# A change to a kernel

A Trainium2 kernel in raw Bass. Each change is traced through the code before it is run; then its result is given, and at the end why.

## The inputs

From the reference program:

~~~python
kernel_name = 'mk_cond_resid_d2_seqx_r4_4d42ba'
~~~

The reference program's inputs, by name, type and shape:

~~~text
x: float32 [32, 256, 256]
cond_1024: float32 [32, 256]
L0_cond_base_up: float32 [256, 256]
L0_cond_base_down: float32 [256, 256]
L0_cond_ln_gamma: float32 [256]
L0_cond_ln_beta: float32 [256]
L0_cond_W1: float32 [256, 256]
L0_cond_bias1: float32 [256]
L0_cond_W2: float32 [256, 8192]
L0_cond_bias2: float32 [8192]
L1_cond_W: float32 [256, 512]
L1_cond_b: float32 [256]
L1_cond_alpha: float32 [256]
~~~

## The kernel

This version passes the check below.

~~~python
from contextlib import ExitStack
import concourse.bass as bass
from concourse import mybir
F32 = mybir.dt.float32
BF16 = mybir.dt.bfloat16
F16 = mybir.dt.float16
F32R = mybir.dt.float32r
ACT = mybir.ActivationFunctionType
ALU = mybir.AluOpType
AX = mybir.AxisListType
P = 128
EPS = 1e-5
GATE_BESIDE = {9: ((0, 1, "lh0"),), 10: ((0, 1, "lh1"),), 11: ((1, 1, "lh0"),), 12: ((1, 1, "lh1"),),
               13: ((0, 1, "hl0"),), 14: ((0, 1, "hl1"), (1, 1, "hl"), (0, 0, "hh")),
               15: ((0, 0, "lh"), (0, 0, "hl"), (1, 0, "hh"), (1, 0, "lh"), (1, 0, "hl0"))}
GATE_ALONE = {9: ((0, 1, "lh"), (1, 1, "lh")), 10: ((0, 1, "hl"),), 11: ((1, 1, "hl"), (0, 0, "hh")),
              12: ((1, 0, "hh"), (0, 0, "lh")), 13: ((1, 0, "lh"), (0, 0, "hl")), 14: ((1, 0, "hl"),)}
WARM_UP = 20
VARIANCE = 6
def build(nc, x, cond, base_up, base_down, gamma, beta, W1, bias1, W2, bias2, W, b, alpha, out):
    B, T, D = x.shape
    C = D // P
    R = W2.shape[1] // (4 * D)
    TB = 512 // B
    NBLK = T // TB
    TOK = B * TB
    BG = P // R
    G = B // BG
    HALF = TOK // 2
    TILE_B = P // TB
    TILES = TOK // P
    EARLY = 3 * TB // 4 - 1
    assert C == 2 and G == 2 and TILES == 4 and NBLK % 2 == 0 and NBLK >= 6
    with ExitStack() as ctx:
        def sb(name, shape, dt=F32):
            return ctx.enter_context(nc.sbuf_tensor(name, shape, dt))
        def bank(name):
            return ctx.enter_context(nc.psum_tensor(name, [P, 512], F32))
        def sem(name):
            return ctx.enter_context(nc.semaphore(name))
        pre_gate = [[bank(f"pre_gate{p}{m}") for m in range(C)] for p in range(2)]
        mlp = [bank(f"mlp{m}") for m in range(C)]
        spare = bank("spare")
        turn = bank("turn")
        ident = sb("ident", [P, P])
        mask = sb("mask", [P, TILE_B, TB])
        w_nat = sb("w_nat", [P, C, 2 * D])
        wT = sb("wT", [P, 2 * C, D])
        wh_rest = sb("wh_rest", [P, C, D])
        wh_part = sb("wh_part", [P, 3, C, D], BF16)
        down = sb("down", [P, C, D])
        up_nat = sb("up_nat", [P, C, D])
        upT = sb("upT", [P, C, D])
        down_hi, down_lo = (sb(f"down_{w}", [P, C, D], F32R) for w in ("hi", "lo"))
        up_hi, up_lo = (sb(f"up_{w}", [P, C, D], F32R) for w in ("hi", "lo"))
        wz_hi, wz_lo = (sb(f"wz_{w}", [P, C, D], F32R) for w in ("hi", "lo"))
        ones_bf = sb("ones_bf", [P, TOK], BF16)
        b_rows = sb("b_rows", [P, D])
        b_rest = sb("b_rest", [P, D])
        b_hi = sb("b_hi", [P, D], BF16)
        b_mid = sb("b_mid", [P, D], BF16)
        b_part = sb("b_part", [P, D], BF16)
        w1 = sb("w1", [P, C, D])
        w2 = sb("w2", [P, 2, 2, C, 4, P * R // 2])
        biasT = sb("biasT", [P, 4, C, R])
        w_all = sb("w_all", [P, 2, P * R])
        adapt = sb("adapt", [P, 4, C, B, R])
        a1T = sb("a1T", [P, G, D])
        b2T = sb("b2T", [P, G, D])
        cond_sb = sb("cond_sb", [B, D])
        cond_sq = sb("cond_sq", [B, D])
        cond_n = sb("cond_n", [B, D])
        stat = sb("stat", [B, 8])
        cols = sb("cols", [P, 4, C])
        leak_col = sb("leak_col", [P, C])
        condT = sb("condT", [P, C, B])
        cT = sb("cT", [P, C, B])
        hidT0 = sb("hidT0", [P, C, B])
        x_nat = sb("x_nat", [P, 2, TILES, D])
        xT = sb("xT", [P, 2, C, TOK])
        u_sb = sb("u_sb", [P, G, 2, P])
        v_sb = sb("v_sb", [P, G, 2, P])
        x_hi, x_lo = (sb(f"x_{w}", [P, C, TOK], F32R) for w in ("hi", "lo"))
        hid = sb("hid", [P, C, TOK])
        hid_hi, hid_lo = (sb(f"hid_{w}", [P, C, TOK], F32R) for w in ("hi", "lo"))
        z_hi, z_lo = (sb(f"z_{w}", [P, C, TB, B], F32R) for w in ("hi", "lo"))
        zp = sb("zp", [P, 2, C, TB, B, 2])
        h_all = sb("h_all", [P, 2, C, TB, B])
        yT = w2[:, 0, 0, 0, :, :].rearrange("p g n -> p (g n)").rearrange("p (a c t) -> p a c t", a=2, c=C)
        y_nat = w2[:, 0, 0, 1, :, :].rearrange("p g n -> p (g n)").rearrange("p (a q d) -> p a q d", a=2, q=TILES)
        gl = sb("gl", [P, C, B, 2])
        pre = [sb("pre0", [P, B, 2]), spare[:, 0:2 * B].rearrange("p (b j) -> p b j", j=2)]
        h_hi = sb("h_hi", [P, C, B], F16)
        h_lo = sb("h_lo", [P, C, B], F16)
        s_small, s_b, s_w, s_base, s_w1, s_bias2, s_x0 = (sem(n) for n in (
            "small_landed", "b_landed", "w_landed", "base_landed", "w1_landed", "bias2_landed", "cond_landed"))
        s_w2 = [[sem(f"w2_landed{j}{k}") for k in range(C)] for j in range(4)]
        s_zero = sem("zeroed")
        s_parts = sem("weight_parts_ready")
        s_ident, s_mask = sem("ident_ready"), sem("mask_ready")
        s_dve, s_act = sem("dve_chain"), sem("act_chain")
        s_prep_pe, s_prep_ev = sem("prep_matmul"), sem("prep_evacuated")
        s_wgen, s_wcopy = sem("adapters_made"), sem("adapters_copied")
        s_wturn, s_adapt = sem("adapters_turned"), sem("adapters_ready")
        s_rows_ps, s_rows = sem("adapter_rows_turned"), sem("adapter_rows_ready")
        s_pairs = sem("pairs_cleared")
        s_normed, s_cond = sem("conditioning_normed"), sem("conditioning_ready")
        s_hid0 = sem("adapter_hidden_ready")
        x_landed = [sem(f"x_landed{p}") for p in range(2)]
        y_stored = [sem(f"y_stored{p}") for p in range(2)]
        x_turned, x_copied = sem("x_turned"), sem("x_copied")
        y_turned, y_copied = sem("y_turned"), sem("y_copied")
        u_made, u_masked = sem("u_made"), sem("u_masked")
        v_made, v_masked = sem("v_made"), sem("v_masked")
        mid_made, hid_made = sem("mid_made"), sem("hid_made")
        mlp_made, z_made = sem("mlp_made"), sem("z_made")
        y_made = sem("y_made")
        last_copied = sem("last_copied")
        x_hi_made, x_lo_made = sem("x_hi_made"), sem("x_lo_made")
        hid_hi_made, hid_lo_made = sem("hid_hi_made"), sem("hid_lo_made")
        z_hi_made, z_lo_made = sem("z_hi_made"), sem("z_lo_made")
        gate_in, gate_out = sem("gate_in"), sem("gate_out")
        pre_made = sem("pre_made")
        hi_made, h_made, lo_made = sem("hi_made"), sem("h_made"), sem("lo_made")
        leaked = sem("leaked")
        def wait(eng, s, value):
            if not isinstance(value, int) or value > 0:
                eng.wait_ge(s, value)
        def landed(n, p):
            return 8 * TILES * (n - p) + 16 * TILES
        def each_block(eng, body, peeled=2):
            for n in (0, 1):
                body(n, n, 0, n + 2 < NBLK, True, n >= 1)
            with eng.Fori(1, (NBLK - peeled) // 2) as i:
                for p in range(2):
                    body(2 * i + p, p, i, True, True, True)
            for n in range(NBLK - peeled, NBLK):
                body(n, n % 2, n // 2, n + 2 < NBLK, n + 1 < NBLK, True)
        block = ctx.enter_context(nc.Block())
        @block.sync
        def _(sp):
            def load_x(n, p):
                for q in range(TILES):
                    sp.dma_start(x_nat[:, p, q, :],
                                 x[q * TILE_B:(q + 1) * TILE_B, bass.ds(n * TB, TB), :]
                                 ).then_inc(x_landed[p], 16)
            def store_y(n, p, half):
                for q in (2 * half, 2 * half + 1):
                    sp.dma_start(out[q * TILE_B:(q + 1) * TILE_B, bass.ds(n * TB, TB), :],
                                 y_nat[:, p, q, :]).then_inc(y_stored[p], 16)
            def load_w2(stage, piece):
                view = W2.rearrange("(k p) (t g j n) -> k t j p g n", p=P, t=2, g=4, j=2)
                for k in range(C):
                    sp.dma_start(w2[:, stage, piece, k, :, :], view[k, 1 - stage, piece]
                                 ).then_inc(s_w2[2 * stage + piece][k], 16)
            sp.dma_start(cond_sb[:, :], cond).then_inc(s_x0, 16)
            load_x(0, 0)
            for i, v in enumerate((gamma, beta, bias1, alpha)):
                sp.dma_start(cols[:, i, :], v.rearrange("(c p) -> p c", p=P),
                             allow_slow_non_contiguous=True).then_inc(s_small, 16)
            load_x(1, 1)
            load_w2(0, 0)
            load_w2(0, 1)
            load_w2(1, 0)
            load_w2(1, 1)
            def body(n, p, i, front, mid, back):
                if not isinstance(n, int) or n + 3 < NBLK:
                    sp.wait_ge(x_turned, 2 * (n + 2))
                    load_x(n + 3, 1 - p)
                if back:
                    for half in range(2):
                        wait(sp, y_copied, 4 * (n - 1) + 2 * half + 2)
                        store_y(n - 1, 1 - p, half)
            sp.wait_ge(x_turned, 2)
            load_x(2, 0)
            each_block(sp, body, peeled=4)
            sp.wait_ge(y_copied, 4 * (NBLK - 1) + 2)
            store_y(NBLK - 1, (NBLK - 1) % 2, 0)
            sp.wait_ge(last_copied, 2)
            store_y(NBLK - 1, (NBLK - 1) % 2, 1)
            for p in range(2):
                sp.wait_ge(y_stored[p], 16 * TILES * NBLK // 2)
        @block.gpsimd
        def _(pool):
            pool.memset(ident[:, :], 0.0).then_inc(s_ident, 1)
            pool.wait_ge(s_ident, 1)
            pool.affine_select(out=ident[:, :], in_=ident[:, :], compare_op=ALU.not_equal, fill=1.0,
                               base=0, pattern=[[-1, P]], channel_multiplier=1).then_inc(s_ident, 1)
            pool.dma_start(w_nat[:, :, :], W.rearrange("(c p) n -> p c n", p=P)).then_inc(s_w, 16)
            pool.dma_start(up_nat[:, :, :], base_up.rearrange("(c p) n -> p c n", p=P)).then_inc(s_base, 16)
            pool.dma_start(down[:, :, :], base_down.rearrange("(c p) n -> p c n", p=P)).then_inc(s_base, 16)
            pool.dma_start(w1[:, :, :], W1.rearrange("(c p) n -> p c n", p=P)).then_inc(s_w1, 16)
            pool.memset(mask[:, :, :], 1.0).then_inc(s_mask, 1)
            pool.wait_ge(s_mask, 1)
            for rows in (slice(0, P // 2), slice(P // 2, P)):
                pool.affine_select(out=mask[rows], in_=mask[rows], compare_op=ALU.is_ge, fill=0.0,
                                   base=0, pattern=[[-R, TILE_B], [0, TB]], channel_multiplier=1).then_inc(s_mask, 1)
            pool.wait_ge(s_mask, 3)
            for rows in (slice(0, P // 2), slice(P // 2, P)):
                pool.affine_select(out=mask[rows], in_=mask[rows], compare_op=ALU.is_ge, fill=0.0,
                                   base=R - 1, pattern=[[R, TILE_B], [0, TB]], channel_multiplier=-1).then_inc(s_mask, 1)
            pool.wait_ge(s_mask, 5)
            pool.memset(zp[:, :, :, :, :, 0].rearrange("p a c s b -> p (a c s b)"), 0.0).then_inc(s_pairs, 1)
        @block.tensor
        def _(pe):
            def turn_x(n, p, half):
                if half == 0:
                    pe.wait_ge(x_landed[p], landed(n, p))
                    wait(pe, x_copied, 4 * n)
                    wait(pe, x_hi_made, 4 * (n - 2))
                    wait(pe, y_copied, 4 * (n - 3))
                else:
                    pe.wait_ge(x_copied, 4 * n + 2)
                    wait(pe, x_hi_made, 4 * (n - 2) + 2 if not isinstance(n, int) or n >= 2 else 0)
                for c in range(C):
                    for q in range(2):
                        mm = pe.transpose(turn[:, (2 * c + q) * P:(2 * c + q + 1) * P],
                                          x_nat[:, p, 2 * half + q, c * P:(c + 1) * P], ident[:, :])
                mm.then_inc(x_turned, 1)
            def turn_y(n, p, half, bnk=turn):
                pe.wait_ge(y_made, 4 * n + 2 * half + 2)
                if half == 0:
                    pe.wait_ge(x_copied, 4 * min(n + 4, NBLK) if isinstance(n, int) else 4 * (n + 4))
                    pe.wait_ge(x_hi_made, 4 * min(n + 2, NBLK - 2) if isinstance(n, int) else 4 * (n + 2))
                elif bnk is turn:
                    pe.wait_ge(y_copied, 4 * n + 2)
                for q in range(2):
                    for c in range(C):
                        t0 = (2 * half + q) * P
                        mm = pe.transpose(bnk[:, (2 * q + c) * P:(2 * q + c + 1) * P],
                                          yT[:, p, c, t0:t0 + P], ident[:, :])
                mm.then_inc(y_turned, 1)
            def project(q, src, g, made, bnk):
                for k in range(C):
                    for j in range(2):
                        t0, b0 = (2 * g + j) * P, (2 * g + j) * TILE_B
                        mm = pe.matmul(bnk[j * P // 2:(j + 1) * P // 2, g * P:(g + 1) * P],
                                       adapt[:, q, k, b0:b0 + TILE_B, :]
                                       .rearrange("p b r -> p (b r)"),
                                       src[:, k, t0:t0 + P], start=(k == 0), stop=(k == C - 1))
                if g == G - 1:
                    mm.then_inc(made, 1)
            def project_x(n, p, g, bnk=mlp[1]):
                if g == 0:
                    pe.wait_ge(x_copied, 4 * (n + 1))
                    if bnk is not spare:
                        pe.wait_ge(z_made, 4 * (n - 1) + 2)
                project(2, xT[:, p, :, :], g, u_made, bnk)
            def project_hid(n, g, bnk=mlp[0]):
                if g == 0:
                    pe.wait_ge(hid_made, 4 * (n + 1))
                    wait(pe, hid_hi_made, 4 * (n - 1) + 2 if bnk is not spare else 0)
                project(1, hid[:, :, :], g, v_made, bnk)
            def product(out_cols, weights, src, m, k, start=False, stop=False):
                return pe.matmul(out_cols, weights[:, k, m * P:(m + 1) * P], src, start=start, stop=stop,
                                 skip_group_check=True)
            def down_base_f32(p, m, k, bank):
                product(bank[:, :], down, xT[:, p, k, :], m, k, start=(k == 0))
            def up_base_f32(m, k):
                product(mlp[m][:, :], upT, hid[:, k, :], m, k, start=(k == 0))
            def parts_product(bank, w_hi, w_lo, src_hi, src_lo, m, k, part, opens):
                half = slice(0, TOK) if len(part) == 2 else slice(int(part[2]) * HALF, (int(part[2]) + 1) * HALF)
                product(bank[:, half], w_lo if part[:2] == "lh" else w_hi,
                        (src_lo if part[:2] == "hl" else src_hi)[:, half], m, k,
                        start=(opens and k == 0 and part in ("hh", "hh0")))
            def down_base(n, m, k, parts):
                for part in parts:
                    if part == "hh":
                        pe.wait_ge(x_hi_made, 4 * (n - 1))
                        if k == 0 and m == 0:
                            pe.wait_ge(z_made, 4 * n)
                        if k == 0 and m == 1:
                            pe.wait_ge(u_masked, 2 * (n + 1))
                    if part[:2] == "hl":
                        pe.wait_ge(x_lo_made, 4 * (n - 1))
                    parts_product(mlp[m], down_hi, down_lo, x_hi[:, k, :], x_lo[:, k, :], m, k, part, True)
            def up_base(n, m, k, parts):
                for part in parts:
                    if part == "hh" and k == 0:
                        pe.wait_ge(hid_hi_made, 4 * n)
                        if m == 0:
                            pe.wait_ge(v_masked, 2 * (n + 1))
                    if part[:2] == "hl":
                        pe.wait_ge(hid_lo_made, 4 * (n - 1) + 2 * (k + 1))
                    parts_product(mlp[m], up_hi, up_lo, hid_hi[:, k, :], hid_lo[:, k, :], m, k, part, True)
            def down_adapter(n, m, groups=(0, 1), banks=mlp):
                pe.wait_ge(u_masked, 2 * (n + 1))
                for g in groups:
                    mm = pe.matmul(banks[m][:, g * HALF:(g + 1) * HALF], b2T[:, g, m * P:(m + 1) * P],
                                   u_sb[:, g, :, :].rearrange("p j t -> p (j t)"), start=False, stop=(g == G - 1), skip_group_check=True)
                if G - 1 in groups:
                    mm.then_inc(mid_made, 1)
            def up_adapter(n, m, groups=(0, 1)):
                pe.wait_ge(v_masked, 2 * (n + 1))
                for g in groups:
                    mm = pe.matmul(mlp[m][:, g * HALF:(g + 1) * HALF], a1T[:, g, m * P:(m + 1) * P],
                                   v_sb[:, g, :, :].rearrange("p j t -> p (j t)"), start=False, stop=(g == G - 1), skip_group_check=True)
                if G - 1 in groups:
                    mm.then_inc(mlp_made, 1)
            def gate_bias(n, p, m):
                wait(pe, gate_out, 2 * TB * (n - 1))
                pe.matmul(pre_gate[p][m][:, :], b_part[:, m * P:(m + 1) * P], ones_bf[:, :],
                          start=True, stop=False, skip_group_check=True)
            def gate_z_f32(m, k, half, stop=False):
                pe.wait_ge(z_made, 4 - 2 * k)
                steps = slice(half * TB // 2, (half + 1) * TB // 2)
                return product(pre_gate[0][m][:, half * HALF:(half + 1) * HALF], wT[:, C:2 * C, :],
                               zp[:, 0, k, steps, :, 1].rearrange("p s b -> p (s b)"), m, k, stop=stop)
            def gate_z(n, p, m, k, parts):
                for part in parts:
                    if part[:2] == "hl":
                        pe.wait_ge(z_lo_made, 4 * n - 2 * k)
                    else:
                        pe.wait_ge(z_hi_made, 4 * n - 2 * k)
                    parts_product(pre_gate[p][m], wz_hi, wz_lo,
                                  z_hi[:, k, :, :].rearrange("p s b -> p (s b)"),
                                  z_lo[:, k, :, :].rearrange("p s b -> p (s b)"), m, k, part, False)
            def side_work(s, n, p, front, mid, back):
                q = 1 - p
                if front and s == 0:
                    turn_x(n + 2, p, 0)
                if mid and s == 0:
                    project_hid(n + 1, 0)
                if mid and s == 1:
                    project_hid(n + 1, 1)
                    up_base(n + 1, 1, 0, ("hh", "lh"))
                if mid and s == 2:
                    up_base(n + 1, 1, 0, ("hl",))
                    up_base(n + 1, 1, 1, ("hh", "lh"))
                    gate_bias(n + 1, q, 0)
                if back and mid and s == 2:
                    pe.wait_ge(gate_out, 2 * (TB * n + s) + 2)
                    gate_z(n, p, 1, 0, ("hl1",))
                if mid and s == 3:
                    up_base(n + 1, 1, 1, ("hl",))
                if front and s == 3:
                    turn_x(n + 2, p, 1)
                if mid and s == 3:
                    up_base(n + 1, 0, 0, ("hh", "lh0"))
                if mid and s == 4:
                    up_adapter(n + 1, 1)
                    up_base(n + 1, 0, 0, ("lh1",))
                if mid and s == 5:
                    up_base(n + 1, 0, 0, ("hl",))
                    up_base(n + 1, 0, 1, ("hh", "lh", "hl0"))
                    gate_bias(n + 1, q, 1)
                if mid and s == 6:
                    up_base(n + 1, 0, 1, ("hl1",))
                    up_adapter(n + 1, 0)
                if front and s == 7:
                    project_x(n + 2, p, 0)
                if back and s == 7:
                    turn_y(n - 1, q, 0)
                if front and s == 8:
                    project_x(n + 2, p, 1)
                if mid and s == 8:
                    gate_z(n + 1, q, 0, 1, ("hh",))
                    gate_z(n + 1, q, 1, 1, ("hh",))
                if front and s == 9:
                    down_base(n + 2, 0, 0, ("hh", "lh", "hl"))
                    down_base(n + 2, 0, 1, ("hh",))
                if front and s == 10:
                    down_base(n + 2, 0, 1, ("lh", "hl"))
                if back and s == 10:
                    turn_y(n - 1, q, 1)
                if front and s == 11:
                    down_base(n + 2, 1, 0, ("hh", "lh", "hl"))
                    down_base(n + 2, 1, 1, ("hh",))
                if front and s == 12:
                    down_adapter(n + 2, 0)
                if front and s == 13:
                    down_base(n + 2, 1, 1, ("lh", "hl"))
                    down_adapter(n + 2, 1, (0,))
                if front and s == 14:
                    down_adapter(n + 2, 1, (1,))
                if mid:
                    for m, k, part in (GATE_BESIDE if front else GATE_ALONE).get(s, ()):
                        gate_z(n + 1, q, m, k, (part,))
                if not back and s in (0, 1, 2, 3):
                    pe.wait_ge(gate_out, 2 * s + s % 2 + 1)
                    gate_z_f32(s % 2, s // 2, 1)
            def step(n, p, s):
                if not (isinstance(n, int) and n == 0 and s == 0):
                    done = 2 * (TB * n + s) - 2
                    for k in range(C):
                        pe.wait_ge(hi_made, done + k + 1)
                        for m in range(C):
                            for w in range(3):
                                pe.matmul(pre_gate[p][m][:, s * B:(s + 1) * B],
                                          wh_part[:, w, k, m * P:(m + 1) * P], h_hi[:, k, :],
                                          start=False, stop=False, skip_group_check=True)
                    for k in range(C):
                        pe.wait_ge(lo_made, done + k + 1)
                        for m in range(C):
                            for w in range(2):
                                mm = pe.matmul(pre_gate[p][m][:, s * B:(s + 1) * B],
                                               wh_part[:, w, k, m * P:(m + 1) * P], h_lo[:, k, :],
                                               start=False, stop=(k == C - 1 and w == 1),
                                               skip_group_check=True)
                            if k == C - 1:
                                mm.then_inc(gate_in, 1)
            def turned(dst, src, n_in=P):
                pe.transpose(dst, src, ident[0:n_in, 0:n_in]).then_inc(s_prep_pe, 1)
            pe.wait_ge(s_ident, 2)
            for _ in range(WARM_UP):
                pe.transpose(mlp[0][:, 0:P], ident[:, :], ident[:, :])
            pe.wait_ge(s_w, 16)
            for i in range(2 * C):
                for j in range(C):
                    c0 = ((i % 2) * C + j) * P
                    mm = pe.transpose(pre_gate[0][i // 2][:, c0:c0 + P],
                                      w_nat[:, j, i * P:(i + 1) * P], ident[:, :])
                if i % 2:
                    mm.then_inc(s_prep_pe, 1)
            pe.wait_ge(s_base, 32)
            for i in range(C):
                for j in range(C):
                    mm = pe.transpose(spare[:, (i * C + j) * P:(i * C + j + 1) * P],
                                      up_nat[:, j, i * P:(i + 1) * P], ident[:, :])
            mm.then_inc(s_prep_pe, 1)
            turn_x(0, 0, 0)
            pe.wait_ge(s_normed, 1)
            for c in range(C):
                turned(pre_gate[1][0][:, c * B:(c + 1) * B], cond_sb[:, c * P:(c + 1) * P], B)
            for c in range(C):
                turned(pre_gate[1][0][:, (C + c) * B:(C + c + 1) * B],
                       cond_n[:, c * P:(c + 1) * P], B)
            turn_x(0, 0, 1)
            pe.wait_ge(s_w1, 16)
            pe.wait_ge(s_cond, 1)
            for m in range(C):
                for k in range(C):
                    mm = pe.matmul(pre_gate[1][1][:, m * B:(m + 1) * B], w1[:, k, m * P:(m + 1) * P],
                                   cT[:, k, :], start=(k == 0), stop=(k == C - 1))
            mm.then_inc(s_prep_pe, 1)
            def make_adapters(stage, piece, chunks=range(C)):
                for k in chunks:
                    pe.wait_ge(s_w2[2 * stage + piece][k], 16)
                    for g in range(4):
                        mm = pe.matmul(pre_gate[0][piece][g * B:(g + 1) * B, :], hidT0[:, k, :],
                                       w2[:, stage, piece, k, g, :],
                                       start=(k == 0), stop=(k == C - 1), tile_position=(0, g * B))
                if C - 1 in chunks:
                    mm.then_inc(s_wgen, 1)
            def turn_adapters(stage, banks):
                pe.wait_ge(s_wcopy, 2 * (stage + 1))
                if stage == 1:
                    pe.wait_ge(u_masked, 4)
                wv = w_all[:, stage, :].rearrange("p (d r) -> p d r", r=R)
                for rh in range(2):
                    for r in range(4):
                        mm = pe.transpose(banks[rh][:, r * P:(r + 1) * P], wv[:, :, 4 * rh + r], ident[:, :])
                    mm.then_inc(s_wturn, 1)
            def turn_rows(stage, q, bnk):
                pe.wait_ge(s_adapt, 2 * (stage + 1))
                for g in range(G):
                    for c in range(C):
                        c0 = (g * C + c) * P
                        mm = pe.transpose(bnk[:, c0:c0 + P],
                                          adapt[:, q, c, g * BG:(g + 1) * BG, :].rearrange("p b r -> p (b r)"),
                                          ident[:, :])
                mm.then_inc(s_rows_ps, 1)
            pe.wait_ge(x_copied, 4)
            for m in range(C):
                for k in range(C):
                    down_base_f32(0, m, k, mlp[m])
            pe.wait_ge(s_prep_ev, 3)
            pe.wait_ge(s_hid0, 1)
            turn_x(1, 1, 0)
            make_adapters(0, 0)
            turn_x(1, 1, 1)
            pe.wait_ge(x_copied, 8)
            for k in range(C):
                down_base_f32(1, 0, k, pre_gate[1][0])
            make_adapters(0, 1)
            down_base_f32(1, 1, 0, pre_gate[1][1])
            turn_adapters(0, (turn, spare))
            down_base_f32(1, 1, 1, pre_gate[1][1])
            make_adapters(1, 0, (0,))
            turn_rows(0, 3, pre_gate[0][1])
            for g in range(G):
                project_x(0, 0, g, spare)
            make_adapters(1, 0, (1,))
            pe.wait_ge(s_rows, 1)
            for m in range(C):
                down_adapter(0, m)
            for g in range(G):
                project_x(1, 1, g, spare)
            make_adapters(1, 1)
            pe.wait_ge(hid_made, 4)
            for k in range(C):
                up_base_f32(0, k)
            turn_adapters(1, (turn, spare))
            for k in range(C):
                up_base_f32(1, k)
            pe.wait_ge(s_adapt, 4)
            for g in range(G):
                project_hid(0, g, spare)
            turn_rows(1, 0, pre_gate[0][1])
            for m in range(C):
                down_adapter(1, m, banks=pre_gate[1])
            pe.wait_ge(s_rows, 2)
            for m in (1, 0):
                up_adapter(0, m)
            for m in range(C):
                gate_bias(0, 0, m)
            for m in range(C):
                for k in range(C):
                    pe.matmul(pre_gate[0][m][:, 0:B], wT[:, k, m * P:(m + 1) * P], condT[:, k, :],
                              start=False, stop=False, skip_group_check=True)
            for k in (1, 0):
                for m in range(C):
                    mm = gate_z_f32(m, k, 0, stop=(k == 0))
                    if k == 0:
                        mm.then_inc(gate_in, 1)
            def body(n, p, i, front, mid, back):
                for s in range(TB):
                    step(n, p, s)
                    side_work(s, n, p, front, mid, back)
            pe.wait_ge(s_parts, 3)
            each_block(nc.tensor, body)
            turn_y(NBLK - 1, (NBLK - 1) % 2, 0)
            turn_y(NBLK - 1, (NBLK - 1) % 2, 1, mlp[0])
        @block.scalar
        def _(act):
            def copy_x(n, p, half, c):
                if c == 0:
                    act.wait_ge(x_turned, 2 * n + half + 1)
                    wait(act, z_made, 4 * (n - 1))
                act.activation(xT[:, p, c, half * HALF:(half + 1) * HALF],
                               turn[:, c * HALF:(c + 1) * HALF], ACT.Copy).then_inc(x_copied, 1)
            def copy_x_hi(n, half, c):
                if half == 0 and c == 0:
                    wait(act, mid_made, 2 * n if not isinstance(n, int) or n > 2 else 0)
                act.activation(x_hi[:, c, half * HALF:(half + 1) * HALF],
                               turn[:, c * HALF:(c + 1) * HALF], ACT.Copy).then_inc(x_hi_made, 1)
            def gelu_hi_piece(n, m, half, banks=mlp):
                c0 = half * HALF
                act.activation(hid_hi[:, m, c0:c0 + HALF], banks[m][:, c0:c0 + HALF],
                               ACT.Gelu).then_inc(hid_hi_made, 1)
            def z_hi_piece(n, p, m, g):
                act.wait_ge(z_made, 4 * n + 2 * (1 - m) + g + 1)
                bs = slice(g * BG, (g + 1) * BG)
                act.activation(z_hi[:, m, :, bs], zp[:, p, m, :, bs, 1], ACT.Copy).then_inc(z_hi_made, 1)
            def copy_y(n, p, half, q):
                if q == 0:
                    act.wait_ge(y_turned, 2 * n + half + 1)
                    if half == 0:
                        wait(act, y_stored[p], 8 * TILES * (n - p))
                act.activation(y_nat[:, p, 2 * half + q, :], turn[:, q * D:(q + 1) * D],
                               ACT.Copy).then_inc(y_copied, 1)
            def gelu_piece(n, m, half, banks=mlp):
                if half == 0:
                    act.wait_ge(mid_made, 2 * n + m + 1)
                c0 = half * HALF
                act.activation(hid[:, m, c0:c0 + HALF], banks[m][:, c0:c0 + HALF],
                               ACT.Gelu).then_inc(hid_made, 1)
            def step(n, p, s):
                t2 = 2 * (TB * n + s)
                for c in range(C):
                    act.wait_ge(gate_in, t2 + c + 1)
                    act.activation(gl[:, c, :, 0], pre_gate[p][c][:, s * B:(s + 1) * B],
                                   ACT.Tanh, scale=0.5).then_inc(gate_out, 1)
                for c in range(C):
                    act.wait_ge(pre_made, t2 + c + 1)
                    act.activation(h_hi[:, c, :], pre[c][:, :, 1], ACT.Tanh).then_inc(hi_made, 1)
                    act.activation(h_all[:, p, c, s, :], pre[c][:, :, 1], ACT.Tanh).then_inc(h_made, 1)
            def side_work(s, n, p, front, mid, back):
                q = 1 - p
                for i in range(2):
                    if mid and back and s == 0:
                        gelu_hi_piece(n + 1, 1, i)
                    if front and s in (1, 4):
                        copy_x(n + 2, p, s // 4, i)
                    if front and s in (2, 5):
                        copy_x_hi(n + 2, s // 5, i)
                    if mid and s in (7, 9):
                        z_hi_piece(n + 1, q, 1 - s // 9, i)
                    if back and s in (8, 11):
                        copy_y(n - 1, q, s // 11, i)
                    if front and s in (13, 15):
                        gelu_piece(n + 2, s // 15, i)
                    if front and s == 14:
                        gelu_hi_piece(n + 2, 0, i)
            act.wait_ge(s_zero, 1)
            for i in range(3):
                nc.scalar.dma_start(b_rows[32 * i:32 * i + 1, :],
                                    b.rearrange("(a d) -> a d", a=1)).then_inc(s_b, 16)
            nc.scalar.dma_start(biasT[:, :, :, :], bias2.rearrange("(q c p r) -> p q c r", q=4, c=C, p=P)
                                ).then_inc(s_bias2, 16)
            act.wait_ge(s_dve, VARIANCE)
            act.activation(stat[:, 3:4], stat[:, 2:3], ACT.Sqrt).then_inc(s_act, 1)
            for c in range(C):
                copy_x(0, 0, 0, c)
            for c in range(C):
                copy_x(0, 0, 1, c)
            act.wait_ge(s_prep_pe, 8)
            act.wait_ge(s_small, 16 * 4)
            for m in range(C):
                last = act.activation(hidT0[:, m, :], pre_gate[1][1][:, m * B:(m + 1) * B], ACT.Gelu,
                                      bias=cols[:, 2, m:m + 1])
            last.then_inc(s_hid0, 1)
            def copy_adapters(stage):
                act.wait_ge(s_wgen, 2 * stage + 1)
                act.activation(w_all[:, stage, 0:512], pre_gate[0][0][:, :], ACT.Copy).then_inc(s_wcopy, 1)
            for c in range(C):
                copy_x(1, 1, 0, c)
            copy_adapters(0)
            for c in range(C):
                copy_x(1, 1, 1, c)
            copy_adapters(1)
            for m in range(C):
                for half in range(2):
                    gelu_piece(0, m, half)
            act.wait_ge(s_rows_ps, 2)
            act.activation(a1T[:, :, :].rearrange("p g n -> p (g n)"), pre_gate[0][1][:, :],
                           ACT.Copy).then_inc(s_rows, 1)
            act.wait_ge(v_made, 1)
            act.wait_ge(mid_made, 4)
            for m in range(C):
                for half in range(2):
                    gelu_piece(1, m, half, pre_gate[1])
                    gelu_hi_piece(1, m, half, pre_gate[1])
            def body(n, p, i, front, mid, back):
                wait(act, y_made, 4 * (n - 1))
                for s in range(TB):
                    step(n, p, s)
                    side_work(s, n, p, front, mid, back)
            each_block(nc.scalar, body)
            for q in range(2):
                copy_y(NBLK - 1, (NBLK - 1) % 2, 0, q)
        @block.vector
        def _(dve):
            def mask_piece(n, made, masked, dst, bnk, j):
                if j == 0:
                    dve.wait_ge(made, n + 1)
                rows = slice(j * P // 2, (j + 1) * P // 2)
                dve.tensor_tensor(dst[rows, :, j, :], bnk[rows, 0:G * P].rearrange("p (g t) -> p g t", g=G),
                                  mask[rows, :, :].rearrange("p (o b) s -> p o (b s)", o=1)
                                  .broadcast_to([P // 2, G, P]), ALU.mult).then_inc(masked, 1)
            def add_y(n, p, g, c, s0=0, s1=TB):
                if g == 0 and c == 0:
                    dve.wait_ge(h_made, 2 * (TB * n + s1))
                    wait(dve, y_turned, 2 * (n - 1))
                bs = slice(g * BG, (g + 1) * BG)
                return dve.scalar_tensor_tensor(
                    yT[:, p, c, g * HALF:(g + 1) * HALF].rearrange("p (b s) -> p b s", b=BG)[:, :, s0:s1],
                    zp[:, p, c, s0:s1, bs, 1].rearrange("p s b -> p b s"), 2.0,
                    h_all[:, p, c, s0:s1, bs].rearrange("p s b -> p b s"), ALU.mult, ALU.add)
            def y_piece(n, p, g, c):
                add_y(n, p, g, c).then_inc(y_made, 1)
            def z_piece(n, p, m, g):
                if g == 0:
                    dve.wait_ge(mlp_made, 2 * n + 2 - m)
                    if m == 1:
                        wait(dve, y_made, 4 * (n - 1))
                c0 = g * HALF
                dve.scalar_tensor_tensor(
                    zp[:, p, m, :, g * BG:(g + 1) * BG, 1].rearrange("p s b -> p b s"),
                    mlp[m][:, c0:c0 + HALF].rearrange("p (b s) -> p b s", b=BG), 0.5,
                    xT[:, p, m, c0:c0 + HALF].rearrange("p (b s) -> p b s", b=BG),
                    ALU.mult, ALU.add).then_inc(z_made, 1)
            def lo_part(dst, full, hi, made):
                dve.tensor_tensor(dst, full, hi.bitcast(F32), ALU.subtract).then_inc(made, 1)
            def x_lo_piece(n, p, half, c):
                dve.wait_ge(x_hi_made, 4 * (n - 2) + 2 * half + c + 1)
                tokens = slice(half * HALF, (half + 1) * HALF)
                lo_part(x_lo[:, c, tokens], xT[:, p, c, tokens], x_hi[:, c, tokens], x_lo_made)
            def hid_lo_piece(n, m, half):
                dve.wait_ge(hid_hi_made, 4 * (n - 1) + 2 * m + half + 1)
                tokens = slice(half * HALF, (half + 1) * HALF)
                lo_part(hid_lo[:, m, tokens], hid[:, m, tokens], hid_hi[:, m, tokens], hid_lo_made)
            def z_lo_piece(n, p, m, g):
                dve.wait_ge(z_hi_made, 4 * (n - 1) + 2 * (1 - m) + g + 1)
                bs = slice(g * BG, (g + 1) * BG)
                lo_part(z_lo[:, m, :, bs], zp[:, p, m, :, bs, 1], z_hi[:, m, :, bs], z_lo_made)
            def leak_h(c, state, p, s):
                dve.scalar_tensor_tensor(gl[:, c, :, 1], state, leak_col[:, c:c + 1],
                                         zp[:, p, c, s, :, 1], ALU.mult, ALU.add).then_inc(leaked, 1)
            def step(n, p, s, front, mid, back):
                t = TB * n + s
                for c in range(C):
                    dve.wait_ge(gate_out, 2 * t + c + 1)
                    dve.wait_ge(leaked, 2 * t + c + 1)
                    dve.tensor_tensor_scan(pre[c][:, :, :].rearrange("p b j -> p (b j)"),
                                           zp[:, p, c, s, :, :].rearrange("p b j -> p (b j)"),
                                           gl[:, c, :, :].rearrange("p b j -> p (b j)"),
                                           0.0, ALU.mult, ALU.add).then_inc(pre_made, 1)
                side_work(s, n, p, front, mid, back)
                for c in range(C):
                    dve.wait_ge(h_made, 2 * t + c + 1)
                    dve.tensor_tensor(h_lo[:, c, :], h_all[:, p, c, s, :], h_hi[:, c, :],
                                      ALU.subtract).then_inc(lo_made, 1)
                if not (isinstance(n, int) and t == T - 1):
                    if s == TB - 1:
                        dve.wait_ge(z_made, 4 * (n + 2))
                    for c in range(C):
                        leak_h(c, h_all[:, p, c, s, :], *((p, s + 1) if s < TB - 1 else (1 - p, 0)))
            def side_work(s, n, p, front, mid, back):
                q = 1 - p
                if back and s == 0:
                    y_piece(n - 1, q, 0, 0)
                if mid and s == 1:
                    hid_lo_piece(n + 1, 1, 0)
                if mid and s == 2:
                    mask_piece(n + 1, v_made, v_masked, v_sb, mlp[0], 0)
                if back and s in (3, 4):
                    y_piece(n - 1, q, 1, s - 3)
                if mid and s in (5, 6):
                    z_piece(n + 1, q, 1, s - 5)
                if mid and s == 7:
                    z_piece(n + 1, q, 0, 0)
                if mid and s == 8:
                    z_lo_piece(n + 1, q, 1, 0)
                if front and s == 9:
                    mask_piece(n + 2, u_made, u_masked, u_sb, mlp[1], 0)
                if mid and s in (11, 12):
                    z_lo_piece(n + 1, q, 0, s - 11)
                if front and s == 15:
                    hid_lo_piece(n + 2, 0, 0)
            def late_side_work(s, n, p, front, mid, back):
                q = 1 - p
                if not mid and s in (11, 12, 13, 14):
                    add_y(n, p, (s - 11) // 2, s % 2 ^ 1, 0, EARLY)
                if back and s == 0:
                    y_piece(n - 1, q, 0, 1)
                if mid and s == 1:
                    hid_lo_piece(n + 1, 1, 1)
                if mid and s == 2:
                    mask_piece(n + 1, v_made, v_masked, v_sb, mlp[0], 1)
                if front and s in (3, 4):
                    x_lo_piece(n + 2, p, 0, s - 3)
                if front and s in (5, 6):
                    x_lo_piece(n + 2, p, 1, s - 5)
                if mid and s == 7:
                    z_piece(n + 1, q, 0, 1)
                if mid and s == 8:
                    z_lo_piece(n + 1, q, 1, 1)
                if front and s == 9:
                    mask_piece(n + 2, u_made, u_masked, u_sb, mlp[1], 1)
                if front and s == 15:
                    hid_lo_piece(n + 2, 0, 1)
            chain = [0]
            def link(ins):
                chain[0] += 1
                ins.then_inc(s_dve, 1)
                dve.wait_ge(s_dve, chain[0])
            dve.memset(b_rows[:, :], 0.0).then_inc(s_zero, 1)
            dve.wait_ge(s_x0, 16)
            link(dve.tensor_reduce(stat[:, 0:1], cond_sb[:, :], AX.X, ALU.add))
            link(dve.tensor_scalar(stat[:, 1:2], stat[:, 0:1], 1.0 / D, None, ALU.mult))
            link(dve.tensor_scalar(cond_n[:, :], cond_sb[:, :], stat[:, 1:2], None, ALU.subtract))
            link(dve.tensor_tensor(cond_sq[:, :], cond_n[:, :], cond_n[:, :], ALU.mult))
            link(dve.tensor_reduce(stat[:, 5:6], cond_sq[:, :], AX.X, ALU.add))
            link(dve.tensor_scalar(stat[:, 2:3], stat[:, 5:6], 1.0 / D, EPS, ALU.mult, ALU.add))
            dve.wait_ge(s_act, 1)
            link(dve.reciprocal(stat[:, 4:5], stat[:, 3:4]))
            dve.tensor_scalar(cond_n[:, :], cond_n[:, :], stat[:, 4:5], None, ALU.mult).then_inc(s_normed, 1)
            dve.wait_ge(s_prep_pe, 2)
            dve.tensor_copy(wT[:, 0:C, :].rearrange("p c n -> p (c n)"), pre_gate[0][0][:, :]).then_inc(s_prep_ev, 1)
            dve.tensor_scalar(wT[:, C:2 * C, :].rearrange("p c n -> p (c n)"), pre_gate[0][1][:, :], 2.0, None,
                              ALU.mult).then_inc(s_prep_ev, 1)
            dve.wait_ge(s_prep_pe, 3)
            dve.tensor_copy(upT[:, :, :].rearrange("p c n -> p (c n)"), spare[:, :]).then_inc(s_prep_ev, 1)
            dve.wait_ge(s_small, 16 * 4)
            dve.wait_ge(s_prep_pe, 7)
            dve.tensor_copy(condT[:, :, :].rearrange("p c b -> p (c b)"), pre_gate[1][0][:, 0:C * B])
            for c in range(C):
                last = dve.tensor_scalar(cT[:, c, :], pre_gate[1][0][:, (C + c) * B:(C + c + 1) * B],
                                         cols[:, 0, c:c + 1], cols[:, 1, c:c + 1], ALU.mult, ALU.add)
            last.then_inc(s_cond, 1)
            link(dve.memset(ones_bf[:, :], 1.0))
            link(dve.memset(u_sb[:, :, :, :].rearrange("p g j t -> p (g j t)"), 0.0))
            link(dve.memset(v_sb[:, :, :, :].rearrange("p g j t -> p (g j t)"), 0.0))
            link(dve.tensor_scalar(leak_col[:, :], cols[:, 3, :], -1.0, 1.0, ALU.mult, ALU.add))
            link(dve.tensor_copy(wh_part[:, 0, :, :], wT[:, 0:C, :]))
            link(dve.tensor_tensor(wh_rest[:, :, :], wT[:, 0:C, :], wh_part[:, 0, :, :], ALU.subtract))
            link(dve.tensor_copy(wh_part[:, 1, :, :], wh_rest[:, :, :]))
            link(dve.tensor_tensor(wh_part[:, 2, :, :], wh_rest[:, :, :], wh_part[:, 1, :, :], ALU.subtract))
            dve.wait_ge(s_b, 16 * 3)
            link(dve.memset(b_part[:, :], 0.0))
            link(dve.tensor_copy(b_hi[:, :], b_rows[:, :]))
            link(dve.tensor_tensor(b_rest[:, :], b_rows[:, :], b_hi[:, :], ALU.subtract))
            link(dve.tensor_copy(b_mid[:, :], b_rest[:, :]))
            link(dve.tensor_copy(b_part[0:1, :], b_hi[0:1, :]))
            link(dve.tensor_copy(b_part[32:33, :], b_mid[32:33, :]))
            link(dve.tensor_tensor(b_part[64:65, :], b_rest[64:65, :], b_mid[64:65, :], ALU.subtract))
            dve.wait_ge(s_base, 32)
            dve.wait_ge(s_prep_ev, 3)
            for hi, lo, full in ((down_hi, down_lo, down[:, :, :]), (up_hi, up_lo, upT[:, :, :]),
                                 (wz_hi, wz_lo, wT[:, C:2 * C, :])):
                link(dve.tensor_copy(hi[:, :, :], full))
                dve.tensor_tensor(lo[:, :, :], full, hi[:, :, :].bitcast(F32), ALU.subtract).then_inc(s_parts, 1)
            def copy_adapters(stage):
                dve.wait_ge(s_wgen, 2 * stage + 2)
                dve.tensor_copy(w_all[:, stage, 512:1024], pre_gate[0][1][:, :]).then_inc(s_wcopy, 1)
            def add_bias2(stage, banks):
                q0 = 2 - 2 * stage
                for rh in range(2):
                    dve.wait_ge(s_wturn, 2 * stage + rh + 1)
                    r0 = 4 * rh
                    dve.tensor_tensor(
                        adapt[:, q0:q0 + 2, :, :, r0:r0 + 4].rearrange("p q c b r -> p (q c) b r"),
                        banks[rh][:, :].rearrange("p (r e b) -> p e b r", r=4, b=B),
                        biasT[:, q0:q0 + 2, :, r0:r0 + 4].rearrange("p q c (o r) -> p (q c) o r", o=1)
                        .broadcast_to([P, 2 * C, B, 4]), ALU.add).then_inc(s_adapt, 1)
            copy_adapters(0)
            dve.wait_ge(s_bias2, 16)
            add_bias2(0, (turn, spare))
            dve.wait_ge(s_rows_ps, 1)
            dve.tensor_copy(b2T[:, :, :].rearrange("p g n -> p (g n)"), pre_gate[0][1][:, :]).then_inc(s_rows, 1)
            dve.wait_ge(s_mask, 5)
            for n in range(2):
                for j in range(2):
                    mask_piece(n, u_made, u_masked, u_sb, spare, j)
            copy_adapters(1)
            add_bias2(1, (turn, spare))
            for j in range(2):
                mask_piece(0, v_made, v_masked, v_sb, spare, j)
            for m in (1, 0):
                for g in range(G):
                    z_piece(0, 0, m, g)
            for half in range(2):
                hid_lo_piece(1, 0, half)
            dve.wait_ge(s_pairs, 1)
            dve.wait_ge(z_made, 4)
            for c in range(C):
                leak_h(c, condT[:, c, :], 0, 0)
            def body(n, p, i, front, mid, back):
                for s in range(TB):
                    step(n, p, s, front, mid, back)
                    late_side_work(s, n, p, front, mid, back)
            each_block(nc.vector, body)
            last, p = NBLK - 1, (NBLK - 1) % 2
            for g in range(G):
                for c in range(C):
                    add_y(last, p, g, c, EARLY, TB).then_inc(y_made, 1)
            dve.wait_ge(y_stored[p], 8 * TILES * (last - p))
            dve.wait_ge(y_turned, 2 * NBLK)
            for q in range(2):
                dve.tensor_copy(y_nat[:, p, 2 + q, :], mlp[0][:, q * D:(q + 1) * D]).then_inc(last_copied, 1)
_INS = ["x", "cond_1024", "L0_cond_base_up", "L0_cond_base_down", "L0_cond_ln_gamma", "L0_cond_ln_beta",
        "L0_cond_W1", "L0_cond_bias1", "L0_cond_W2", "L0_cond_bias2", "L1_cond_W", "L1_cond_b",
        "L1_cond_alpha"]
def kernel(**inputs):
    import numpy as np
    import concourse.bacc as bacc
    from concourse.bass_utils import run_bass_kernel_spmd
    nc = bacc.Bacc("TRN2", target_bir_lowering=False, num_devices=1)
    arrays, args = {}, []
    for name in _INS:
        a = np.ascontiguousarray(inputs[name])
        arrays[f"in_{name}"] = a
        args.append(nc.dram_tensor(f"in_{name}", a.shape, mybir.dt.from_np(a.dtype), kind="ExternalInput").ap())
    shape = inputs["x"].shape
    args.append(nc.dram_tensor("out_0", shape, F32, kind="ExternalOutput").ap())
    build(nc, *args)
    r = run_bass_kernel_spmd(nc, [arrays], core_ids=[0])
    return r.results[0]["out_0"]
~~~

## The check

Each version is built for the chip and then run in the instruction-level simulator with its race detector on. The run must end, and the outputs must be finite and agree with the reference within bounds. A version can fail by a data race, a semaphore race, a deadlock, NaN or inf, wrong values, a read of memory that it has not written, or a refusal by the build. The simulator fills memory that was never written with NaN and refuses most reads of bytes that still belong to an earlier tile.

## Change 1, to the kernel above

~~~diff
--- before.py
+++ after.py
@@ -218,7 +218,7 @@
                                           x_nat[:, p, 2 * half + q, c * P:(c + 1) * P], ident[:, :])
                 mm.then_inc(x_turned, 1)
             def turn_y(n, p, half, bnk=turn):
-                pe.wait_ge(y_made, 4 * n + 2 * half + 2)
+                pe.wait_ge(y_made, 4 * n + half + 3)
                 if half == 0:
                     pe.wait_ge(x_copied, 4 * min(n + 4, NBLK) if isinstance(n, int) else 4 * (n + 4))
                     pe.wait_ge(x_hi_made, 4 * min(n + 2, NBLK - 2) if isinstance(n, int) else 4 * (n + 2))
@@ -639,7 +639,7 @@
                                   mask[rows, :, :].rearrange("p (o b) s -> p o (b s)", o=1)
                                   .broadcast_to([P // 2, G, P]), ALU.mult).then_inc(masked, 1)
             def add_y(n, p, g, c, s0=0, s1=TB):
-                if g == 0 and c == 0:
+                if g == 0 and c == 1:
                     dve.wait_ge(h_made, 2 * (TB * n + s1))
                     wait(dve, y_turned, 2 * (n - 1))
                 bs = slice(g * BG, (g + 1) * BG)
@@ -652,8 +652,7 @@
             def z_piece(n, p, m, g):
                 if g == 0:
                     dve.wait_ge(mlp_made, 2 * n + 2 - m)
-                    if m == 1:
-                        wait(dve, y_made, 4 * (n - 1))
+                    wait(dve, y_made, 4 * (n - 1) - 2 * m)
                 c0 = g * HALF
                 dve.scalar_tensor_tensor(
                     zp[:, p, m, :, g * BG:(g + 1) * BG, 1].rearrange("p s b -> p b s"),
@@ -698,19 +697,21 @@
                         leak_h(c, h_all[:, p, c, s, :], *((p, s + 1) if s < TB - 1 else (1 - p, 0)))
             def side_work(s, n, p, front, mid, back):
                 q = 1 - p
-                if back and s == 0:
-                    y_piece(n - 1, q, 0, 0)
+                if mid and back and s == 0:
+                    hid_lo_piece(n + 1, 0, 1)
                 if mid and s == 1:
                     hid_lo_piece(n + 1, 1, 0)
                 if mid and s == 2:
                     mask_piece(n + 1, v_made, v_masked, v_sb, mlp[0], 0)
                 if back and s in (3, 4):
-                    y_piece(n - 1, q, 1, s - 3)
+                    y_piece(n - 1, q, 4 - s, 4 - s)
                 if mid and s in (5, 6):
                     z_piece(n + 1, q, 1, s - 5)
                 if mid and s == 7:
                     z_piece(n + 1, q, 0, 0)
-                if mid and s == 8:
+                if front and s == 8:
+                    x_lo_piece(n + 2, p, 1, 1)
+                if mid and s == 10:
                     z_lo_piece(n + 1, q, 1, 0)
                 if front and s == 9:
                     mask_piece(n + 2, u_made, u_masked, u_sb, mlp[1], 0)
@@ -721,7 +722,7 @@
             def late_side_work(s, n, p, front, mid, back):
                 q = 1 - p
                 if not mid and s in (11, 12, 13, 14):
-                    add_y(n, p, (s - 11) // 2, s % 2 ^ 1, 0, EARLY)
+                    add_y(n, p, s % 2 ^ 1, (14 - s) // 2, 0, EARLY)
                 if back and s == 0:
                     y_piece(n - 1, q, 0, 1)
                 if mid and s == 1:
@@ -730,16 +731,16 @@
                     mask_piece(n + 1, v_made, v_masked, v_sb, mlp[0], 1)
                 if front and s in (3, 4):
                     x_lo_piece(n + 2, p, 0, s - 3)
-                if front and s in (5, 6):
-                    x_lo_piece(n + 2, p, 1, s - 5)
+                if back and s == 5:
+                    y_piece(n - 1, q, 1, 0)
+                if front and s == 6:
+                    x_lo_piece(n + 2, p, 1, 0)
                 if mid and s == 7:
                     z_piece(n + 1, q, 0, 1)
-                if mid and s == 8:
+                if mid and s == 10:
                     z_lo_piece(n + 1, q, 1, 1)
                 if front and s == 9:
                     mask_piece(n + 2, u_made, u_masked, u_sb, mlp[1], 1)
-                if front and s == 15:
-                    hid_lo_piece(n + 2, 0, 1)
             chain = [0]
             def link(ins):
                 chain[0] += 1
@@ -832,8 +833,8 @@
                     late_side_work(s, n, p, front, mid, back)
             each_block(nc.vector, body)
             last, p = NBLK - 1, (NBLK - 1) % 2
-            for g in range(G):
-                for c in range(C):
+            for c in (1, 0):
+                for g in range(G):
                     add_y(last, p, g, c, EARLY, TB).then_inc(y_made, 1)
             dve.wait_ge(y_stored[p], 8 * TILES * (last - p))
             dve.wait_ge(y_turned, 2 * NBLK)
~~~

### Trace

1. Hunks in order.
 - `turn_y`: the `y_made` threshold goes from 4n+2·half+2 to 4n+half+3; it guards `yT`.
 - `add_y`: the `h_made`/`y_turned` waits move to the piece (g=0, c=1).
 - `z_piece`: the `y_made` wait becomes `4*(n-1) - 2*m`, for both m; it guards `zp`.
 - Vector `side_work`: s=0 runs `hid_lo_piece(n+1,0,1)` under `mid and back`; s=3,4 run y pieces (1,1), (0,0); s=8 runs `x_lo_piece(n+2,p,1,1)`; `z_lo_piece(n+1,q,1,0)` moves from s=8 to s=10.
 - `late_side_work`: the early `add_y` order changes; `y_piece(1,0)` at s=5; only `x_lo_piece(1,0)` at s=6; `z_lo_piece(1,1)` at s=10; the s=15 `hid_lo_piece(n+2,0,1)` is gone.
 - Tail: final `add_y` runs c=1 first, g inside.
 Sizes: TB=16, B=32, HALF=256, EARLY=11.

2. What order do the y pieces take? For block n-1 inside block n: late s=0 (0,1); s=3 `y_piece(n-1, q, 1, 1)`; s=4 `y_piece(n-1, q, 0, 0)`; late s=5 (1,0). Counts reach 4(n-1)+1, +2, +3, +4. `turn_y` half 0 reads tokens 0..255 for both c, thus (0,1) and (0,0), complete at +3. Half 1 reads (1,1) and (1,0), complete at +4. The new threshold `4 * n + half + 3` gives exactly 3 and 4.

3. Does the first piece carry the waits? It is (0,1), and `if g == 0 and c == 1` fires there: `h_made` ≥ 2·16·n for block n-1, `y_turned` ≥ 2(n-2), which means the block two earlier (same parity of `yT`) has been transposed. Piece (0,0) now comes third and needs nothing further, since the same queue already waited.

4. Last block: at s=11 the arguments are (s%2^1, (14-s)//2) = (0,1); s=12 (1,1); s=13 (0,0); s=14 (1,0). All four pieces are covered once, with the wait at s=11 for `h_made` ≥ 2(16n+11), steps 0..10, already made. The columns are 0..10. The tail writes columns 11..15 in the same order (0,1), (1,1), (0,0), (1,0), with the wait for all 16 steps first. After the third, `y_made` is 4n+3 and half 0 is complete, including the early columns, written by earlier instructions on the strict FIFO Vector queue. `turn_y` half 1 into `mlp[0]` waits for 4n+4.

5. Can `z_piece` overwrite `zp` still read by a y piece? In block n, s=5, m=1 has argument n+1 and waits 4n-2 = 4(n-1)+2, so (0,1) and (1,1), the two readers of `zp[:, q, 1]`, are complete. The (1,0) piece issued late at s=5 reads `zp[:, q, 0]`, which m=1 does not touch. At s=7, m=0 waits 4n, all four; (1,0) was issued at late s=5, so the wait can be met. Block 0: values -2 and 0, skipped by `value > 0`; prologue values -4 and -6 also skipped, and no y piece precedes them. The first trip in the dynamic loop, n=2: m=1 waits for 6 and m=0 for 8; pieces of block 1 raise the count from 4 to 8. The expression has the form already used in register waits.

6. Is `h_all` released properly? ScalarE at block n+1 waits `y_made` ≥ 4n before writing parity q. The last reader, (1,0), gives 4n. It is issued in block n at s=5, so no cycle.

7. `hid_lo` coverage: (·,0,0) for block n+2 is issued at s=15 of front blocks n=0..NBLK-3, thus blocks 2..NBLK-1. The moved half is issued in n=1..NBLK-2 for n+1, again 2..NBLK-1. Block 1 gets both in the prologue, and n=0 has `back` false, so no duplicate. Increment order stays (0,0),(0,1),(1,0),(1,1).
 Its wait is `hid_hi_made` ≥ 4n+2, given by ScalarE's s=14 in the prior block. The first hl reader, `up_base(n+1, 1, 0, ("hl",))` at s=2, waits 4n+2, covering both halves of k=0; the k=1 one at s=3 waits 4n+4, met by the s=1 pieces.
 Could `hid` or `hid_hi` for m=0 be rewritten first? The rewrites come at s=13 and s=14, after `mid_made` increments by TensorE, which itself waited on `hid_lo_made` at s=2. Ordered.

8. `x_lo`: order (0,0),(0,1),(1,0),(1,1) at late 3, 4, 6 and side 8. Its `x_hi_made` wait reaches 4n+4, from ScalarE s=5. TensorE's hl at s=9 waits `x_lo_made` ≥ 4(n+1), full. TensorE step 9 needs `lo_made` of step 8, issued after this piece, so no wait loop. For reuse of `xT[p]`, `copy_x(n+2)` waits `z_made` 4(n+1), whose increments come from block n-1's Vector work, while `x_lo_piece(n,…,1,1)` ran in block n-2. `x_hi` reuse waits `mid_made`, issued after TensorE consumed that `x_lo_made`. Overwriting the previous `x_lo` is ordered by that same `mid_made` wait, through `x_hi_made`.

9. `z_lo` at s=10: the sharpest case is block NBLK-2, where `GATE_ALONE` has 10: (0,1,"hl"). There TensorE waits `z_lo_made` ≥ 4(n+1)-2 = 4n+2, which needs both m=1 pieces, the second in Vector late s=10. Does this loop? TensorE's `step(10)` has already issued `gate_in` for step 10. ScalarE makes `gate_out` and then `h_made` from it and `pre_made`; Vector's s=10 needs only those plus its own `leaked` from s=9 and `z_hi_made` from s=7. None of this needs TensorE's s=11. The wait is a stall, not a cycle.
 With `front`, the first hl is at s=13. The m=0 pieces at s=11,12 still follow m=1, so counts keep their meaning; k=0 hl parts at s=13 (alone) and s=15 or 14 (beside) wait 4n+4.
 Old `z_lo` readers, the latest `hl1` in TensorE s=2, precede TensorE steps whose semaphores Vector has followed by s=10.

10. PSUM: no changed piece adds a bank. The z pieces read `mlp` at the same steps, guarded by `mlp_made`; TensorE's rewrites of `mlp[1]` and `mlp[0]` still wait `z_made`. Operand shapes and dtypes are those of existing pieces; no new allocation.

11. Weighing: the riskiest access is the m=1 `z_piece` write over `zp` after only two y pieces, closed by `wait(dve, y_made, 4 * (n - 1) - 2 * m)` and the c=1-first order; the next is the half-0 transpose after three counts, closed by (0,0) being third. The step-10 wait is reachable. No fault was found; the forecast is a pass.

Verdict before the run: it passes the check (chance of passing: 93 in 100).

### Result

The version passed the check.

## Why change 1 passed

A near version deadlocked:

~~~text
DeadlockException: Deadlock detected!
simulate(): machine quiescent with 58 timeline(s) still parked — deadlock:
  core 0 I-1201: parked on SemWait { wait: SyncWait { sync_type: semaphore, id: 162, ant_name: Some("lo_made"), wait_mode: sem_ge_imm, wait_value: Some(43), wait_reg: None }, receive_overhead_ns: 29 }
  core 0 I-4012: parked on SemWai
~~~

From that version to this one (the hunks that bear on the fault; 3 others are left out):

~~~diff
--- before.py
+++ after.py
@@ -653,6 +653,5 @@
                 if g == 0:
                     dve.wait_ge(mlp_made, 2 * n + 2 - m)
-                    if m == 1:
-                        wait(dve, y_made, 4 * (n - 1))
+                    wait(dve, y_made, 4 * (n - 1) - 2 * m)
                 c0 = g * HALF
                 dve.scalar_tensor_tensor(
@@ -706,11 +705,11 @@
                     mask_piece(n + 1, v_made, v_masked, v_sb, mlp[0], 0)
                 if back and s in (3, 4):
-                    y_piece(n - 1, q, s - 3, 4 - s)
+                    y_piece(n - 1, q, 4 - s, 4 - s)
                 if mid and s in (5, 6):
                     z_piece(n + 1, q, 1, s - 5)
                 if mid and s == 7:
                     z_piece(n + 1, q, 0, 0)
-                if back and s == 8:
-                    y_piece(n - 1, q, 1, 1)
+                if front and s == 8:
+                    x_lo_piece(n + 2, p, 1, 1)
                 if mid and s == 10:
                     z_lo_piece(n + 1, q, 1, 0)
@@ -724,7 +723,7 @@
                 q = 1 - p
                 if not mid and s in (11, 12, 13, 14):
-                    add_y(n, p, (s - 11) // 2, s % 2 ^ 1, 0, EARLY)
+                    add_y(n, p, s % 2 ^ 1, (14 - s) // 2, 0, EARLY)
                 if back and s == 0:
-                    y_piece(n - 1, q, 0, 0)
+                    y_piece(n - 1, q, 0, 1)
                 if mid and s == 1:
                     hid_lo_piece(n + 1, 1, 1)
@@ -733,6 +732,8 @@
                 if front and s in (3, 4):
                     x_lo_piece(n + 2, p, 0, s - 3)
-                if front and s in (5, 6):
-                    x_lo_piece(n + 2, p, 1, s - 5)
+                if back and s == 5:
+                    y_piece(n - 1, q, 1, 0)
+                if front and s == 6:
+                    x_lo_piece(n + 2, p, 1, 0)
                 if mid and s == 7:
                     z_piece(n + 1, q, 0, 1)
~~~

The tightest place is `z_piece` for m=1, called by Vector at s=5 before that step's `h_lo` writes. It must not overwrite `zp` still read by a y piece, nor wait for a y piece issued later on the same queue. Here (0,1), (1,1) and (0,0) are issued by s=4, so `y_made` reaches 4(n-1)+3 in block n. `wait(dve, y_made, 4 * (n - 1) - 2 * m)`, with argument n+1, asks for 4n-2. The two c=1 readers are in by then. Piece (1,0), late in s=5, reads `zp` c=0, and the m=0 call at s=7 asks for 4n.

The near version kept `wait(dve, y_made, 4 * (n - 1))` at m=1 but issued its fourth piece by `if back and s == 8:`. In block 1 it wants 4 with 3 reached, and the step s=8 lies behind that wait. Vector never writes `h_lo` of step 5 (t=21), whose increments are 43 and 44. TensorE at s=6 waits for 2(16+6)-2+1 = 43, exactly the printed `lo_made` value. The rule comes from the code: one in-order queue cannot meet its own wait with a later instruction.

The trace in hindsight. The forecast was right. Step 5 decided it: 4n-2 for m=1, 4n for m=0, with (1,0) touching only `zp` c=0. Steps 2 and 4 support it with the c=1-first order.

Step 9 has a false part: "the k=0 hl parts at s=13 (alone) and s=15 or 14 (beside)". `GATE_ALONE` has them at 13 and 14. `GATE_BESIDE` has them at 15 only; its 14 entry holds k=1 hl parts and a k=0 hh. The threshold 4n+4 stands and the verdict is unaffected.

The simulator pass settles, for the simulator, the doubts on the moved `hid_lo`, `x_lo` and `z_lo` pieces; none was run on a chip.

To carry over. When work pieces on an in-order engine are reordered around a counting wait on that same engine, recount how many increments are issued before the wait, and check that the pieces counted are those that read the bytes about to be overwritten.
